# A change to a kernel

A Trainium2 kernel in Tile for eight cores. Each change is traced through the code before it is run; then its result is given, and at the end why.

## The inputs

From the reference program:

~~~python
kernel_name = 'mk_seq_preln_d1_jaxref_r8_8ba3ef'
~~~

The reference program's inputs, by name, type and shape, before any split over the cores:

~~~text
L0_attn_x: bfloat16 [4, 1024, 128]
L0_attn_Wq: bfloat16 [128, 128]
L0_attn_bq: bfloat16 [128]
L0_attn_Wk: bfloat16 [128, 128]
L0_attn_bk: bfloat16 [128]
L0_attn_Wv: bfloat16 [128, 128]
L0_attn_bv: bfloat16 [128]
L0_attn_Wo: bfloat16 [128, 128]
L0_attn_bo: bfloat16 [128]
L0_ffn_Wg: bfloat16 [128, 8]
L0_ffn_Ws1: bfloat16 [128, 256]
L0_ffn_Ws3: bfloat16 [128, 256]
L0_ffn_Ws2: bfloat16 [256, 128]
L0_ffn_We1: bfloat16 [8, 128, 256]
L0_ffn_We3: bfloat16 [8, 128, 256]
L0_ffn_We2: bfloat16 [8, 256, 128]
~~~

## The kernel

This version passes the check below.

~~~python
from contextlib import ExitStack
import ml_dtypes
import numpy as np
from concourse import bass, mybir
BF = mybir.dt.bfloat16
FH = mybir.dt.float16
F32 = mybir.dt.float32
ACT = mybir.ActivationFunctionType
ALU = mybir.AluOpType
ENG = mybir.EngineType
EPS = 1e-5
H, NS = 16, 4
MASKED = -60000.0
SCALE = 1.0 / float(np.sqrt(8.0))
def input_shard_spec():
    return {"L0_attn_x": (("core_a", "core_b"), None, None)}
def kernel(tc, ins, outs):
    nc = tc.nc
    out = outs[0]
    x = ins["L0_attn_x"]
    pid = nc.partition_id()
    par = nc.snap(pid & 1)
    k = np.arange(128)[:, None]
    i = np.arange(64)[None, :]
    masks = np.stack([np.where(k <= 2 * i + p, 0.0, MASKED) for p in range(2)], 0).astype(np.float16)
    mask_d = nc.inline_tensor(masks, name="causal_masks")
    hm = np.zeros((128, H, 128), np.float16)
    for h in range(H):
        hm[8 * h : 8 * h + 8, h, :] = 1.0
    hm_d = nc.inline_tensor(hm, name="head_masks")
    eyes = np.stack([np.eye(128, dtype=ml_dtypes.bfloat16).view(np.float16), np.eye(128, dtype=np.float16)], 1)
    id_d = nc.inline_tensor(eyes, name="idents_bf_fh")
    sel = np.zeros((8, 8, 128), np.float16)
    for e in range(8):
        sel[e, e, :] = 1.0
    sel_d = nc.inline_tensor(sel, name="expert_sel")
    with ExitStack() as st:
        cp = st.enter_context(tc.sbuf_pool(name="const", bufs=1))
        wk = st.enter_context(tc.sbuf_pool(name="work", bufs=2))
        pp = st.enter_context(tc.sbuf_pool(name="probs", bufs=8))
        sm = st.enter_context(tc.sbuf_pool(name="small", bufs=4))
        ff = st.enter_context(tc.sbuf_pool(name="ffn", bufs=4))
        psS = st.enter_context(tc.psum_pool(name="psS", bufs=2))
        psA = st.enter_context(tc.psum_pool(name="psA", bufs=1))
        fb = st.enter_context(tc.sbuf_pool(name="ffnb", bufs=18))
        tl = st.enter_context(tc.sbuf_pool(name="tail", bufs=10))
        psH = st.enter_context(tc.psum_pool(name="psH", bufs=2))
        x_sb = cp.tile([128, 8, 128], BF, name="x_sb")
        xv = x[0].rearrange("(s p) d -> p s d", p=128)
        idents = cp.tile([128, 2, 128], FH, name="idents")
        ident, idh = idents[:, 0, :].bitcast(BF), idents[:, 1, :]
        wraw = cp.tile([128, 4, 128], BF, name="wraw")
        bqk = cp.tile([128, 2], BF, name="bqk")
        hmask = cp.tile([128, H, 128], FH, name="hmask")
        bvo = cp.tile([128, 2, 128], BF, name="bvo")
        cmask = cp.tile([128, 64], FH, name="cmask")
        xq = cp.tile([128, NS, 128], BF, name="xq")
        wg = cp.tile([128, 8], BF, name="wg")
        esel = cp.tile([8, 8, 128], FH, name="esel")
        w1 = cp.tile([128, 9, 256], BF, name="w1")
        w3 = cp.tile([128, 9, 256], BF, name="w3")
        w2 = cp.tile([128, 9, 2, 128], BF, name="w2")
        def attn_in(nm):
            return ins["L0_attn_" + nm]
        def ffn_in(nm):
            return ins["L0_ffn_" + nm]
        nc.sync.dma_start(out=x_sb[:, 0:2, :], in_=xv[:, 0:2, :])
        nc.scalar.dma_start(out=idents[:], in_=id_d[:, :, :])
        nc.sync.dma_start(out=wraw[:, 0, :], in_=attn_in("Wq")[:, :])
        nc.scalar.dma_start(out=wraw[:, 1, :], in_=attn_in("Wk")[:, :])
        nc.sync.dma_start(out=hmask[:, 0:8, :], in_=hm_d[:, 0:8, :])
        nc.sync.dma_start(out=bqk[:, 0:1], in_=attn_in("bq")[:, None])
        nc.sync.dma_start(out=bqk[:, 1:2], in_=attn_in("bk")[:, None])
        nc.gpsimd.dma_start(out=cmask[:], in_=mask_d[bass.ds(par, 1), :, :].rearrange("o k i -> (o k) i"))
        nc.sync.dma_start(out=x_sb[:, 2:4, :], in_=xv[:, 2:4, :])
        nc.sync.dma_start(out=wraw[:, 2, :], in_=attn_in("Wv")[:, :])
        nc.sync.dma_start(out=bvo[:, 0, :], in_=attn_in("bv")[None, :].to_broadcast([128, 128]))
        nc.sync.dma_start(out=hmask[:, 8:16, :], in_=hm_d[:, 8:16, :])
        nc.sync.dma_start(out=x_sb[:, 4:8, :], in_=xv[:, 4:8, :])
        nc.sync.dma_start(out=wraw[:, 3, :], in_=attn_in("Wo")[:, :])
        nc.sync.dma_start(out=bvo[:, 1, :], in_=attn_in("bo")[None, :].to_broadcast([128, 128]))
        nc.gpsimd.dma_start(
            out=xq[:], in_=x[0].rearrange("(j p t) d -> p j t d", p=128, t=2)[:, :, bass.ds(par, 1), :].rearrange("p j t d -> p j (t d)")
        )
        nc.sync.dma_start(out=wg[:], in_=ffn_in("Wg")[:, :])
        nc.sync.dma_start(out=esel[:], in_=sel_d[:, :, :])
        nc.sync.dma_start(out=w1[:, 8, :], in_=ffn_in("Ws1")[:, :])
        nc.sync.dma_start(out=w3[:, 8, :], in_=ffn_in("Ws3")[:, :])
        nc.sync.dma_start(out=w2[:, 8], in_=ffn_in("Ws2").rearrange("(c f) d -> f c d", f=128))
        nc.sync.dma_start(out=w1[:, 0:8, :], in_=ffn_in("We1").rearrange("e d f -> d e f"))
        nc.sync.dma_start(out=w3[:, 0:8, :], in_=ffn_in("We3").rearrange("e d f -> d e f"))
        for c in range(2):
            nc.sync.dma_start(out=w2[:, 0:8, c, :], in_=ffn_in("We2").rearrange("e (c f) d -> c f e d", f=128)[c])
        nhalf = cp.tile([128, 8], F32, name="nhalf")
        vaug = cp.tile([128, 8, H, 9], BF, name="vaug")
        bqkf = cp.tile([128, 2], F32, name="bqkf")
        idf = cp.tile([128, 128], F32, name="idf")
        wT = cp.tile([128, 3, 128], BF, name="wT")
        woT = cp.tile([128, 128], F32, name="woT")
        epst = cp.tile([128, 1], F32, name="epst")
        xn = cp.tile([128, 8, 128], FH, name="xn")
        xT = cp.tile([128, 8, 128], FH, name="xT")
        kT = cp.tile([128, 8, 128], FH, name="kT")
        qm = [cp.tile([128, H, 128], FH, name=f"qm{j}") for j in range(NS)]
        mv = cp.tile([128, 8, 2], F32, name="mv")
        rstd = cp.tile([128, 8], F32, name="rstd")
        xb = cp.tile([128, NS, 128], F32, name="xb")
        osb = [cp.tile([128, 128], BF, name=f"osb{j}") for j in range(NS)]
        every = [cp.tile([128, 8, 128], BF, name=f"every{j}") for j in range(NS)]
        xTq = xT[:].rearrange("p s t -> p (s t)").rearrange("p (j i t) -> p j i t", j=NS, t=2)
        sched = tc.manual_schedule(engines={ENG.PE, ENG.Activation, ENG.DVE, ENG.Pool})
        st.enter_context(sched)
        qs = {}
        def bn(src, mvt):
            stt = sm.tile([128, 6], F32, name="bnst")
            nc.vector.bn_stats(stt[:], src)
            nc.vector.bn_aggr(mvt, stt[:])
        def p_stats(j):
            stt = sm.tile([128, 2, 6], F32, name="bnst2")
            for n in range(2):
                nc.vector.bn_stats(stt[:, n, :], x_sb[:, 2 * j + n, :])
            for n in range(2):
                nc.vector.bn_aggr(mv[:, 2 * j + n, :], stt[:, n, :])
        def p_rstd_pool(j):
            sl = slice(2 * j, 2 * j + 2)
            ve = sm.tile([128, 2], F32, name="ve")
            nc.vector.tensor_scalar_add(ve[:], mv[:, sl, 1], EPS)
            nc.gpsimd.tensor_tensor(rstd[:, sl], ve[:], nhalf[:, 0:2], ALU.pow)
        def p_xn(j, eng):
            for s in (2 * j, 2 * j + 1):
                eng.tensor_scalar(xn[:, s, :], x_sb[:, s, :], mv[:, s, 0:1], rstd[:, s : s + 1], ALU.subtract, ALU.mult)
        def p_xT_mm(j):
            pt = psH.tile([128, 2, 128], FH, tag="hg", name="pt")
            for s in (2 * j, 2 * j + 1):
                nc.tensor.transpose(pt[:, s - 2 * j, :], xn[:, s, :], idh)
            return pt
        def p_xT_cp(j, pt):
            nc.vector.tensor_copy(xT[:, 2 * j : 2 * j + 2, :], pt[:])
        def p_qk_mm(j):
            pk = psH.tile([128, 512], F32, tag="hg", name="pk")
            nc.tensor.matmul(pk[:, 0:128], wT[:, 0, :], xTq[:, j, :, bass.ds(par, 1)], start=True, stop=True)
            nc.tensor.matmul(pk[:, 256:512], wT[:, 1, :], xT[:, 2 * j : 2 * j + 2, :], start=True, stop=True)
            return pk
        def p_qk_cp(j, pk):
            q = wk.tile([128, 128], FH, name="q")
            qs[j] = q
            nc.vector.tensor_scalar_add(q[:], pk[:, 0:128], bqkf[:, 0:1])
            kp = pk[:, 256:512].rearrange("p (s t) -> p s t", s=2)
            kt = kT[:, 2 * j : 2 * j + 2, :]
            if j == 0:
                nc.scalar.activation(kt, kp, ACT.Identity, bias=bqkf[:, 1:2])
            else:
                nc.vector.tensor_scalar_add(kt, kp, bqkf[:, 1:2])
        def p_qm(j, eng, h0, n):
            eng.tensor_tensor(qm[j][:, h0 : h0 + n, :], qs[j][:].unsqueeze(1).to_broadcast([128, n, 128]), hmask[:, h0 : h0 + n, :], ALU.mult)
        def p_v_mm(j):
            pv_ = psH.tile([128, 2, 128], F32, tag="hg", name="pvp")
            for s in (2 * j, 2 * j + 1):
                nc.tensor.matmul(pv_[:, s - 2 * j, :], xT[:, s, :], wT[:, 2, :], start=True, stop=True)
            return pv_
        def p_v_cp(j, pv_):
            for s in (2 * j, 2 * j + 1):
                nc.vector.tensor_tensor(
                    vaug[:, s, :, 0:8],
                    pv_[:, s - 2 * j, :].rearrange("p (h d) -> p h d", h=H),
                    bvo[:, 0, :].rearrange("p (h d) -> p h d", h=H),
                    ALU.add,
                )
        def p_wT_mm(n):
            pw = psH.tile([128, 128], BF, tag="hg", name="pw")
            nc.tensor.transpose(pw[:], wraw[:, n, :], ident)
            return pw
        def p_wT_cp(n, pw):
            nc.vector.tensor_copy(woT[:] if n == 3 else wT[:, n, :], pw[:])
        units = []
        for j in range(NS):
            order = [2 * j, 2 * j + 1] + list(range(2 * j))
            for kb in order:
                if kb == 2 * j + 1:
                    units.append((j, kb, list(range(16)), 64))
                else:
                    units.append((j, kb, list(range(8)), 0))
                    units.append((j, kb, list(range(8, 16)), 0))
        n_u = len(units)
        s_tiles, p_tiles, pv_t = {}, {}, {}
        last_of = {j: max(u for u in range(n_u) if units[u][0] == j) for j in range(NS)}
        pv_left = {j: sum(len(un[2]) for un in units if un[0] == j) for j in range(NS)}
        pv_first = {j: True for j in range(NS)}
        def e_qk(u):
            j, kb, heads, c0 = units[u]
            n = len(heads)
            s = psS.tile([128, 1024], F32, tag="S", name="S")
            s_tiles[u] = s
            for g in range(2):
                hs = heads[g * n // 2 : (g + 1) * n // 2]
                m = kb >= 2 * j
                nc.tensor.matmul(
                    s[:, 512 * g : 512 * (g + 1)], kT[:, kb, :], qm[j][:, hs[0] : hs[-1] + 1, c0:128], start=True, stop=not m
                )
                if m:
                    sv = s[:, 512 * g : 512 * (g + 1)].rearrange("p (h q) -> p h q", h=n // 2)[:, :, 0:64]
                    nc.tensor.matmul(sv, idh, cmask[:].unsqueeze(1).to_broadcast([128, n // 2, 64]), start=False, stop=True)
        def e_exp(u):
            j, kb, heads, c0 = units[u]
            n, w = len(heads), 128 - c0
            p = pp.tile([128, n, w], BF, tag="P", name="P")
            p_tiles[u] = p
            nc.scalar.activation(p[:], s_tiles.pop(u)[:].rearrange("p (h q) -> p h q", h=n), ACT.Exp, scale=SCALE)
        def e_pv(u):
            j, kb, heads, c0 = units[u]
            if j not in pv_t:
                pv_t[j] = psA.tile([128, H, 9], F32, tag="pv", name="pv")
            p = p_tiles.pop(u)
            for a, h in enumerate(heads):
                pv_left[j] -= 1
                nc.tensor.matmul(
                    pv_t[j][c0:128, h, :], p[:, a, :], vaug[:, kb, h, :], start=pv_first[j], stop=pv_left[j] == 0, skip_group_check=True
                )
                pv_first[j] = False
        x1s, x2Ts, ys = {}, {}, {}
        def misc(shape, dt, name):
            return psA.tile(shape, dt, tag="misc", name=name)
        def g_post(j):
            pv = pv_t[j]
            rl = sm.tile([128, H], F32, name="rl")
            nc.vector.reciprocal(rl[:], pv[:, :, 8])
            a = wk.tile([128, H, 8], F32, name="a")
            nc.vector.tensor_tensor(a[:], pv[:, :, 0:8], rl[:].unsqueeze(2).to_broadcast([128, H, 8]), ALU.mult)
            yield
            pt = misc([128, 128], F32, "pat")
            nc.tensor.transpose(pt[:], a[:].rearrange("p h d -> p (h d)"), idf[:])
            yield
            aT = wk.tile([128, 128], F32, name="aT")
            nc.vector.tensor_copy(aT[:], pt[:])
            po = misc([128, 128], F32, "po")
            nc.tensor.matmul(po[:], aT[:], woT[:], start=True, stop=True)
            yield
            x1 = wk.tile([128, 128], F32, name="x1")
            x1s[j] = x1
            nc.vector.tensor_tensor(x1[:], po[:], xb[:, j, :], ALU.add)
            mv2 = sm.tile([128, 2], F32, name="mv2")
            bn(x1[:], mv2[:])
            ve = sm.tile([128, 1], F32, name="ve2")
            nc.vector.tensor_scalar_add(ve[:], mv2[:, 1:2], EPS)
            r2 = sm.tile([128, 1], F32, name="r2")
            nc.gpsimd.tensor_tensor(r2[:], ve[:], nhalf[:, 0:1], ALU.pow)
            yield
            xn2 = wk.tile([128, 128], FH, name="xn2")
            nc.vector.tensor_scalar(xn2[:], x1[:], mv2[:, 0:1], r2[:], ALU.subtract, ALU.mult)
            pt2 = misc([128, 128], FH, "pt2")
            nc.tensor.transpose(pt2[:], xn2[:], idh)
            yield
            x2T = wk.tile([128, 9, 128], FH, name="x2T")
            x2Ts[j] = x2T
            nc.vector.tensor_copy(x2T[:, 8, :], pt2[:])
            pg = misc([128, 8], F32, "pg")
            pgs[j] = pg
            nc.tensor.matmul(pg[:], x2T[:, 8, :], wg[:], start=True, stop=True)
            yield
        pgs = {}
        def e_gate(j):
            th = sm.tile([128, 8], F32, name="th")
            nc.scalar.activation(th[:], pgs[j][:], ACT.Tanh, scale=0.5)
            return th
        def e_topk(th):
            g = sm.tile([128, 8], F32, name="g")
            nc.vector.tensor_scalar(g[:], th[:], 0.5, 0.5, ALU.mult, ALU.add)
            m8 = sm.tile([128, 8], F32, name="m8")
            nc.vector.max(m8[:], g[:])
            den = sm.tile([128, 1], F32, name="den")
            nc.vector.memset(m8[:, 2:8], -1.0)
            nc.vector.tensor_tensor(den[:], m8[:, 0:1], m8[:, 1:2], ALU.add)
            rest = sm.tile([128, 8], F32, name="rest")
            nc.vector.match_replace(rest[:], m8[:], g[:], 0.0)
            rden = sm.tile([128, 1], F32, name="rden")
            nc.vector.reciprocal(rden[:], den[:])
            seln = sm.tile([128, 8], F32, name="seln")
            nc.vector.tensor_tensor(seln[:], g[:], rest[:], ALU.subtract)
            wgt = sm.tile([128, 8], FH, name="wgt")
            nc.vector.tensor_scalar(wgt[:], seln[:], rden[:], None, ALU.mult)
            return wgt
        def e_wgt_mm(wgt):
            pwt = misc([8, 128], FH, "pwt")
            nc.tensor.transpose(pwt[:], wgt[:], idh)
            return pwt
        def e_wgt_cp(pwt):
            wgT = sm.tile([8, 128], FH, name="wgT")
            nc.vector.tensor_copy(wgT[:], pwt[:])
            return wgT
        def e_wx_mm(wgT, c):
            pb = psH.tile([128, 4, 128], F32, tag="hg", name="pb")
            for e in range(4):
                nc.tensor.matmul(pb[:, e, :], esel[:, 4 * c + e, :], wgT[:], start=True, stop=True)
            return pb
        def e_wx(j, pb, c):
            x2T = x2Ts[j]
            nc.vector.tensor_tensor(x2T[:, 4 * c : 4 * c + 4, :], pb[:], x2T[:, 8, :].unsqueeze(1).to_broadcast([128, 4, 128]), ALU.mult)
        def g_route(j):
            th = e_gate(j)
            yield
            pwt = e_wgt_mm(e_topk(th))
            yield
            wgT = e_wgt_cp(pwt)
            pb = e_wx_mm(wgT, 0)
            yield
            e_wx(j, pb, 0)
            pb = e_wx_mm(wgT, 1)
            yield
            e_wx(j, pb, 1)
        def mm_h(o, j, e):
            for f in range(2):
                nc.tensor.matmul(o[:, f, :], w1[:, e, 128 * f : 128 * f + 128], x2Ts[j][:, 8, :], start=True, stop=True)
        def mm_g(o, j, e):
            for f in range(2):
                nc.tensor.matmul(o[:, f, :], w3[:, e, 128 * f : 128 * f + 128], x2Ts[j][:, e, :], start=True, stop=True)
        def mm_y(j, b, e, first, last):
            for f in range(2):
                nc.tensor.matmul(ys[j][:], b[:, f, :], w2[:, e, f, :], start=first and f == 0, stop=last and f == 1)
        ORDER = (8, 0, 1, 2, 3, 4, 5, 6, 7)
        prods = {}
        def f_mm(j, e):
            hg = psH.tile([128, 2, 2, 128], F32, tag="hg", name="hg")
            mm_h(hg[:, 0], j, e)
            mm_g(hg[:, 1], j, e)
            return hg
        def f_tanh(hg):
            t = ff.tile([128, 2, 128], BF, name="t")
            nc.scalar.activation(t[:], hg[:, 0], ACT.Tanh, scale=0.5)
            return t
        def f_prod(j, e, hg, t):
            a = ff.tile([128, 2, 128], BF, name="fa")
            nc.vector.scalar_tensor_tensor(a[:], t[:], 1.0, hg[:, 0], ALU.add, ALU.mult)
            b = fb.tile([128, 2, 128], BF, name="fb")
            nc.vector.tensor_tensor(b[:], a[:], hg[:, 1], ALU.mult)
            prods[j, e] = b[:]
        def e_out(j, k):
            nc.vector.scalar_tensor_tensor(osb[j][:], ys[j][:], k, x1s[j][:], ALU.mult, ALU.add)
        def wide_h(s, j, es):
            for n, e in enumerate(es):
                mm_h(s[:, n], j, e)
        def wide_g(s, j, es):
            for n, e in enumerate(es):
                mm_g(s[:, n], j, e)
        def wide_silu(h, es):
            a = tl.tile([128, len(es), 2, 128], BF, tag="tsilu", name="tsilu")
            nc.scalar.activation(a[:], h[:, 0 : len(es)], ACT.Silu)
            return a
        def wide_prod(a, g, j, es, k):
            b = tl.tile([128, len(es), 2, 128], BF, tag="tprod", name="tprod")
            nc.vector.scalar_tensor_tensor(b[:], a[:], k, g[:, 0 : len(es)], ALU.mult, ALU.mult)
            for n, e in enumerate(es):
                prods[j, e] = b[:, n]
        def wide_tile():
            s = psS.tile([128, 2, 2, 2, 128], F32, tag="S", name="S")
            return s[:, 0], s[:, 1]
        def tail(j, jp, left):
            jobs = [left[n : n + 2] for n in range(0, len(left), 2)]
            post = g_post(j)
            def job(es):
                h, g = wide_tile()
                wide_h(h, jp, es)
                wide_g(g, jp, es)
                return es, g, wide_silu(h, es)
            def job_end(es, g, a):
                wide_prod(a, g, jp, es, 2.0)
            next(post)
            live = [job(es) for es in jobs[:2]]
            next(post)
            next(post)
            next(post)
            for jb in live:
                job_end(*jb)
            live = [job(es) for es in jobs[2:]]
            next(post)
            for jb in live:
                job_end(*jb)
            next(post)
            th = e_gate(j)
            hg = psH.tile([128, 2, 1, 2, 128], F32, tag="hg", name="hg8")
            mm_h(hg[:, 0, 0], j, 8)
            mm_g(hg[:, 1, 0], j, 8)
            pairs = [[0, 1], [2, 3], [4, 5], [6, 7]]
            silu = [None] * 4
            h_t, g_t = [None] * 4, [None] * 4
            a8 = wide_silu(hg[:, 0], [8])
            for n in range(2):
                h_t[n], g_t[n] = wide_tile()
                wide_h(h_t[n], j, pairs[n])
                silu[n] = wide_silu(h_t[n], pairs[n])
            if jp is not None:
                ys[jp] = psA.tile([128, 128], F32, tag="pv", name="y_prev")
                for e in ORDER:
                    mm_y(jp, prods[jp, e], e, e == 8, e == 7)
            wgt = e_topk(th)
            pwt = e_wgt_mm(wgt)
            e_out(jp, 1.0 / 6.0)
            send(jp)
            wide_prod(a8, hg[:, 1], j, [8], 1.0)
            wgT = e_wgt_cp(pwt)
            for c in range(2):
                e_wx(j, e_wx_mm(wgT, c), c)
            h_t[2] = psA.tile([128, 2, 2, 128], F32, tag="pv", name="h45")[:]
            wide_h(h_t[2], j, pairs[2])
            silu[2] = wide_silu(h_t[2], pairs[2])
            ys[j] = misc([128, 128], F32, "y")
            mm_y(j, prods[j, 8], 8, True, False)
            for n in range(4):
                if n == 2:
                    g_t[2] = psH.tile([128, 2, 2, 128], F32, tag="hg", name="g45")[:]
                wide_g(g_t[n], j, pairs[n])
                wide_prod(silu[n], g_t[n], j, pairs[n], 1.0)
                if n == 0:
                    h_t[3], g_t[3] = wide_tile()
                    wide_h(h_t[3], j, pairs[3])
                    silu[3] = wide_silu(h_t[3], pairs[3])
                if n > 0:
                    for e in pairs[n - 1]:
                        mm_y(j, prods[j, e], e, False, False)
            for e in pairs[3]:
                mm_y(j, prods[j, e], e, False, e == 7)
            e_out(j, 1.0 / 3.0)
        ov = out.rearrange("b (j p t) d -> j p b t d", j=NS, t=2)
        def send(j):
            inc = cc.remote_dma_broadcast_einops(every[j][:], osb[j][:], remote_sem=cc.sems[j], repeat="R p f -> S p R f")
            cc.wait_inc(cc.sems[j], inc, acquire=[every[j][:]])
            nc.sync.dma_start(out=ov[j], in_=every[j][:].rearrange("p (b t) d -> p b t d", t=2))
        cc = st.enter_context(tc.collective(replica_groups=[list(range(8))], shared_outs=[e[:] for e in every], sems=NS))
        warm = cp.tile([128, 512], FH, name="warm")
        nc.vector.memset(warm[:], 0.0)
        nc.vector.memset(epst[:], EPS)
        nc.gpsimd.memset(nhalf[:], -0.5)
        nc.gpsimd.memset(vaug[:, :, :, 8:9], 1.0)
        nc.gpsimd.tensor_copy(idf[:], ident)
        wps = psA.tile([128, 512], F32, tag="misc", name="wps")
        def warm_up(n):
            for _ in range(n):
                nc.tensor.matmul(wps[:], warm[:, 0:128], warm[:], start=True, stop=True)
        warm_up(3)
        p_stats(0)
        sd = sm.tile([128, 2], F32, name="sd")
        nc.scalar.activation(sd[:], mv[:, 0:2, 1], ACT.Sqrt, bias=epst[:])
        nc.vector.reciprocal(rstd[:, 0:2], sd[:])
        pw = psH.tile([128, 2, 128], BF, tag="hg", name="pwqk")
        for n in range(2):
            nc.tensor.transpose(pw[:, n, :], wraw[:, n, :], ident)
        warm_up(1)
        nc.scalar.copy(wT[:, 0:2, :], pw[:])
        nc.scalar.preload_act_table(ACT.Exp)
        p_xn(0, nc.vector)
        pt = p_xT_mm(0)
        warm_up(1)
        p_xT_cp(0, pt)
        p_stats(1)
        p_rstd_pool(1)
        nc.vector.tensor_copy(bqkf[:], bqk[:])
        pk = p_qk_mm(0)
        warm_up(2)
        p_qk_cp(0, pk)
        p_qm(0, nc.vector, 0, 4)
        p_qm(0, nc.vector, 4, 4)
        e_qk(0)
        p_qm(0, nc.vector, 8, 8)
        p_xn(1, nc.vector)
        e_qk(1)
        pw = p_wT_mm(2)
        pt = p_xT_mm(1)
        p_wT_cp(2, pw)
        p_xT_cp(1, pt)
        pk = p_qk_mm(1)
        pvp = p_v_mm(0)
        p_qk_cp(1, pk)
        p_qm(1, nc.vector, 0, 4)
        p_qm(1, nc.vector, 4, 4)
        p_v_cp(0, pvp)
        def g_prologue():
            p_stats(2)
            p_rstd_pool(2)
            p_qm(1, nc.vector, 8, 8)
            pw = p_wT_mm(3)
            yield
            p_wT_cp(3, pw)
            p_xn(2, nc.vector)
            pvp = p_v_mm(1)
            nc.gpsimd.tensor_tensor(xb[:], xq[:], bvo[:, 1, :].unsqueeze(1).to_broadcast([128, NS, 128]), ALU.add)
            yield
            p_v_cp(1, pvp)
            pt = p_xT_mm(2)
            yield
            p_xT_cp(2, pt)
            pk = p_qk_mm(2)
            p_stats(3)
            p_rstd_pool(3)
            yield
            p_qk_cp(2, pk)
            pvp = p_v_mm(2)
            p_qm(2, nc.gpsimd, 0, 4)
            yield
            p_qm(2, nc.gpsimd, 4, 4)
            p_v_cp(2, pvp)
            p_xn(3, nc.vector)
            pt = p_xT_mm(3)
            yield
            p_qm(2, nc.gpsimd, 8, 4)
            p_xT_cp(3, pt)
            pk = p_qk_mm(3)
            yield
            p_qm(2, nc.gpsimd, 12, 4)
            p_qk_cp(3, pk)
            pvp = p_v_mm(3)
            yield
            p_v_cp(3, pvp)
            for g in range(0, H, 4):
                p_qm(3, nc.gpsimd, g, 4)
                yield
        pros, posts = [g_prologue()], []
        def step(queue):
            while queue:
                if next(queue[0], "end") != "end":
                    return True
                queue.pop(0)
            return False
        todo = []
        def g_slot_post(j):
            yield from g_post(j)
            yield from g_route(j)
            todo.extend((j, e) for e in ORDER)
        RATE = [1 + (u % 3 == 0) for u in range(n_u)]
        pend_pv, flight, y_jobs = [], [], []
        for u in range(n_u):
            e_exp(u)
            ts = [(j, e, hg, f_tanh(hg)) for j, e, hg in flight]
            if 2 <= u + 1 < n_u:
                e_qk(u + 1)
            fresh = any(w >= 0 and units[w][0] != units[u][0] for w in (u - 1, u - 2))
            pend_pv.append((u + (2 if fresh or u < 8 else 1), u))
            for dl, v in sorted(pend_pv):
                if dl <= u:
                    e_pv(v)
                    pend_pv.remove((dl, v))
                    if pv_left[units[v][0]] == 0 and units[v][0] < NS - 1:
                        posts.append(g_slot_post(units[v][0]))
                        next(posts[-1])
            if y_jobs:
                j = y_jobs[0]
                if j not in ys:
                    ys[j] = misc([128, 128], F32, "y")
                    for e in ORDER[:5]:
                        mm_y(j, prods[j, e], e, e == 8, False)
                else:
                    for e in ORDER[5:]:
                        mm_y(j, prods[j, e], e, False, e == 7)
                    e_out(j, 1.0 / 6.0)
                    send(j)
                    y_jobs.pop(0)
            else:
                step(posts)
            for j, e, hg, t in ts:
                f_prod(j, e, hg, t)
                if e == 7:
                    y_jobs.append(j)
            step(pros)
            flight = []
            for _ in range(RATE[u] if u < n_u - 1 else 0):
                if todo:
                    j, e = todo.pop(0)
                    flight.append((j, e, f_mm(j, e)))
        nc.scalar.preload_act_table_set("silu_and_others")
        for dl, v in sorted(pend_pv):
            e_pv(v)
        assert not posts and not y_jobs and all(j == NS - 2 for j, e in todo), (len(posts), y_jobs, todo)
        tail(NS - 1, NS - 2, [e for j, e in todo])
        send(NS - 1)
~~~

## The check

Each version is built for the chip and then run in the instruction-level simulator with its race detector on. The run must end, and the outputs must be finite and agree with the reference within bounds. A version can fail by a data race, a semaphore race, a deadlock, NaN or inf, wrong values, a read of memory that it has not written, or a refusal by the build. The simulator fills memory that was never written with NaN and refuses most reads of bytes that still belong to an earlier tile. Tile gives a tile its slot at its first write; tiles of one tag take their slots in the order in which the code first writes them, while other ready work may be reordered; a deadlock over slots is found when the kernel is built. The race detector takes semaphore waits and drains, with what follows from them, as order. Queue order serves between TensorE's matmuls and transposes, except in the row-tile case below; on another engine it does not order a compute instruction's write after an earlier compute instruction's read, whatever the distance. It also counts as data races, when nothing orders them, two engines on one PSUM bank and 32-partition quadrant, reads included; two matmuls from different row tiles of one tiling mode into one bank and quadrant; and two Pool instructions in which different Q7 cores both read or both write the same 16 partitions, the cores being counted from each operand's start partition. A wait on an engine's compute instruction covers its earlier compute instructions. Most reads of SBUF or PSUM bytes last written under another tensor's name are refused, padding included.

## Change 1, to the kernel above

~~~diff
--- before.py
+++ after.py
@@ -18,8 +18,8 @@
     nc = tc.nc
     out = outs[0]
     x = ins["L0_attn_x"]
-    pid = nc.partition_id()
-    par = nc.snap(pid & 1)
+    par = nc.gpsimd.partition_id() & 1
+    par_pe = {}
     k = np.arange(128)[:, None]
     i = np.arange(64)[None, :]
     masks = np.stack([np.where(k <= 2 * i + p, 0.0, MASKED) for p in range(2)], 0).astype(np.float16)
@@ -138,7 +138,7 @@
             nc.vector.tensor_copy(xT[:, 2 * j : 2 * j + 2, :], pt[:])
         def p_qk_mm(j):
             pk = psH.tile([128, 512], F32, tag="hg", name="pk")
-            nc.tensor.matmul(pk[:, 0:128], wT[:, 0, :], xTq[:, j, :, bass.ds(par, 1)], start=True, stop=True)
+            nc.tensor.matmul(pk[:, 0:128], wT[:, 0, :], xTq[:, j, :, bass.ds(par_pe[0], 1)], start=True, stop=True)
             nc.tensor.matmul(pk[:, 256:512], wT[:, 1, :], xT[:, 2 * j : 2 * j + 2, :], start=True, stop=True)
             return pk
         def p_qk_cp(j, pk):
@@ -223,90 +223,92 @@
         def g_post(j):
             pv = pv_t[j]
             rl = sm.tile([128, H], F32, name="rl")
-            nc.vector.reciprocal(rl[:], pv[:, :, 8])
             a = wk.tile([128, H, 8], F32, name="a")
-            nc.vector.tensor_tensor(a[:], pv[:, :, 0:8], rl[:].unsqueeze(2).to_broadcast([128, H, 8]), ALU.mult)
-            yield
+            yield [
+                lambda: nc.vector.reciprocal(rl[:], pv[:, :, 8]),
+                lambda: nc.vector.tensor_tensor(a[:], pv[:, :, 0:8], rl[:].unsqueeze(2).to_broadcast([128, H, 8]), ALU.mult),
+            ]
             pt = misc([128, 128], F32, "pat")
             nc.tensor.transpose(pt[:], a[:].rearrange("p h d -> p (h d)"), idf[:])
-            yield
+            yield None
             aT = wk.tile([128, 128], F32, name="aT")
-            nc.vector.tensor_copy(aT[:], pt[:])
+            yield [lambda: nc.vector.tensor_copy(aT[:], pt[:])]
             po = misc([128, 128], F32, "po")
             nc.tensor.matmul(po[:], aT[:], woT[:], start=True, stop=True)
-            yield
+            yield None
             x1 = wk.tile([128, 128], F32, name="x1")
             x1s[j] = x1
-            nc.vector.tensor_tensor(x1[:], po[:], xb[:, j, :], ALU.add)
             mv2 = sm.tile([128, 2], F32, name="mv2")
-            bn(x1[:], mv2[:])
+            stt = sm.tile([128, 6], F32, name="bnst")
             ve = sm.tile([128, 1], F32, name="ve2")
-            nc.vector.tensor_scalar_add(ve[:], mv2[:, 1:2], EPS)
+            yield [
+                lambda: nc.vector.tensor_tensor(x1[:], po[:], xb[:, j, :], ALU.add),
+                lambda: nc.vector.bn_stats(stt[:], x1[:]),
+                lambda: nc.vector.bn_aggr(mv2[:], stt[:]),
+                lambda: nc.vector.tensor_scalar_add(ve[:], mv2[:, 1:2], EPS),
+            ]
             r2 = sm.tile([128, 1], F32, name="r2")
             nc.gpsimd.tensor_tensor(r2[:], ve[:], nhalf[:, 0:1], ALU.pow)
-            yield
+            yield None
             xn2 = wk.tile([128, 128], FH, name="xn2")
-            nc.vector.tensor_scalar(xn2[:], x1[:], mv2[:, 0:1], r2[:], ALU.subtract, ALU.mult)
+            yield [lambda: nc.vector.tensor_scalar(xn2[:], x1[:], mv2[:, 0:1], r2[:], ALU.subtract, ALU.mult)]
             pt2 = misc([128, 128], FH, "pt2")
             nc.tensor.transpose(pt2[:], xn2[:], idh)
-            yield
+            yield None
             x2T = wk.tile([128, 9, 128], FH, name="x2T")
             x2Ts[j] = x2T
-            nc.vector.tensor_copy(x2T[:, 8, :], pt2[:])
+            yield [lambda: nc.vector.tensor_copy(x2T[:, 8, :], pt2[:])]
             pg = misc([128, 8], F32, "pg")
             pgs[j] = pg
             nc.tensor.matmul(pg[:], x2T[:, 8, :], wg[:], start=True, stop=True)
-            yield
-        pgs = {}
+            yield None
+        pgs, ths = {}, {}
         def e_gate(j):
-            th = sm.tile([128, 8], F32, name="th")
-            nc.scalar.activation(th[:], pgs[j][:], ACT.Tanh, scale=0.5)
-            return th
-        def e_topk(th):
+            ths[j] = sm.tile([128, 8], F32, name="th")
+            nc.scalar.activation(ths[j][:], pgs.pop(j)[:], ACT.Tanh, scale=0.5)
+        def topk(th):
             g = sm.tile([128, 8], F32, name="g")
-            nc.vector.tensor_scalar(g[:], th[:], 0.5, 0.5, ALU.mult, ALU.add)
             m8 = sm.tile([128, 8], F32, name="m8")
-            nc.vector.max(m8[:], g[:])
             den = sm.tile([128, 1], F32, name="den")
-            nc.vector.memset(m8[:, 2:8], -1.0)
-            nc.vector.tensor_tensor(den[:], m8[:, 0:1], m8[:, 1:2], ALU.add)
             rest = sm.tile([128, 8], F32, name="rest")
-            nc.vector.match_replace(rest[:], m8[:], g[:], 0.0)
             rden = sm.tile([128, 1], F32, name="rden")
-            nc.vector.reciprocal(rden[:], den[:])
             seln = sm.tile([128, 8], F32, name="seln")
-            nc.vector.tensor_tensor(seln[:], g[:], rest[:], ALU.subtract)
             wgt = sm.tile([128, 8], FH, name="wgt")
-            nc.vector.tensor_scalar(wgt[:], seln[:], rden[:], None, ALU.mult)
-            return wgt
-        def e_wgt_mm(wgt):
+            return wgt, [
+                lambda: nc.vector.tensor_scalar(g[:], th[:], 0.5, 0.5, ALU.mult, ALU.add),
+                lambda: nc.vector.max(m8[:], g[:]),
+                lambda: nc.vector.memset(m8[:, 2:8], -1.0),
+                lambda: nc.vector.tensor_tensor(den[:], m8[:, 0:1], m8[:, 1:2], ALU.add),
+                lambda: nc.vector.match_replace(rest[:], m8[:], g[:], 0.0),
+                lambda: nc.vector.reciprocal(rden[:], den[:]),
+                lambda: nc.vector.tensor_tensor(seln[:], g[:], rest[:], ALU.subtract),
+                lambda: nc.vector.tensor_scalar(wgt[:], seln[:], rden[:], None, ALU.mult),
+            ]
+        def g_route(j):
+            wgt, ops = topk(ths[j])
+            yield ops
             pwt = misc([8, 128], FH, "pwt")
             nc.tensor.transpose(pwt[:], wgt[:], idh)
-            return pwt
-        def e_wgt_cp(pwt):
+            yield None
             wgT = sm.tile([8, 128], FH, name="wgT")
-            nc.vector.tensor_copy(wgT[:], pwt[:])
-            return wgT
-        def e_wx_mm(wgT, c):
-            pb = psH.tile([128, 4, 128], F32, tag="hg", name="pb")
-            for e in range(4):
-                nc.tensor.matmul(pb[:, e, :], esel[:, 4 * c + e, :], wgT[:], start=True, stop=True)
-            return pb
-        def e_wx(j, pb, c):
+            yield [lambda: nc.vector.tensor_copy(wgT[:], pwt[:])]
             x2T = x2Ts[j]
-            nc.vector.tensor_tensor(x2T[:, 4 * c : 4 * c + 4, :], pb[:], x2T[:, 8, :].unsqueeze(1).to_broadcast([128, 4, 128]), ALU.mult)
-        def g_route(j):
-            th = e_gate(j)
-            yield
-            pwt = e_wgt_mm(e_topk(th))
-            yield
-            wgT = e_wgt_cp(pwt)
-            pb = e_wx_mm(wgT, 0)
-            yield
-            e_wx(j, pb, 0)
-            pb = e_wx_mm(wgT, 1)
-            yield
-            e_wx(j, pb, 1)
+            for c in range(2):
+                pb = misc([128, 4, 128], F32, "pb")
+                for e in range(4):
+                    nc.tensor.matmul(pb[:, e, :], esel[:, 4 * c + e, :], wgT[:], start=True, stop=True)
+                yield None
+                yield [
+                    lambda pb=pb, c=c: nc.vector.tensor_tensor(
+                        x2T[:, 4 * c : 4 * c + 4, :], pb[:], x2T[:, 8, :].unsqueeze(1).to_broadcast([128, 4, 128]), ALU.mult
+                    )
+                ]
+                todo.extend((j, e) for e in range(4 * c, 4 * c + 4))
+            yield None
+        def run(gen):
+            for r in gen:
+                for op in r or ():
+                    op()
         def mm_h(o, j, e):
             for f in range(2):
                 nc.tensor.matmul(o[:, f, :], w1[:, e, 128 * f : 128 * f + 128], x2Ts[j][:, 8, :], start=True, stop=True)
@@ -329,10 +331,12 @@
             return t
         def f_prod(j, e, hg, t):
             a = ff.tile([128, 2, 128], BF, name="fa")
-            nc.vector.scalar_tensor_tensor(a[:], t[:], 1.0, hg[:, 0], ALU.add, ALU.mult)
             b = fb.tile([128, 2, 128], BF, name="fb")
-            nc.vector.tensor_tensor(b[:], a[:], hg[:, 1], ALU.mult)
             prods[j, e] = b[:]
+            return [
+                lambda: nc.vector.scalar_tensor_tensor(a[:], t[:], 1.0, hg[:, 0], ALU.add, ALU.mult),
+                lambda: nc.vector.tensor_tensor(b[:], a[:], hg[:, 1], ALU.mult),
+            ]
         def e_out(j, k):
             nc.vector.scalar_tensor_tensor(osb[j][:], ys[j][:], k, x1s[j][:], ALU.mult, ALU.add)
         def wide_h(s, j, es):
@@ -356,6 +360,10 @@
         def tail(j, jp, left):
             jobs = [left[n : n + 2] for n in range(0, len(left), 2)]
             post = g_post(j)
+            def stage():
+                for op in next(post):
+                    op()
+                next(post)
             def job(es):
                 h, g = wide_tile()
                 wide_h(h, jp, es)
@@ -363,19 +371,21 @@
                 return es, g, wide_silu(h, es)
             def job_end(es, g, a):
                 wide_prod(a, g, jp, es, 2.0)
-            next(post)
+            stage()
             live = [job(es) for es in jobs[:2]]
-            next(post)
-            next(post)
-            next(post)
+            stage()
+            stage()
             for jb in live:
                 job_end(*jb)
-            live = [job(es) for es in jobs[2:]]
-            next(post)
-            for jb in live:
+            live = [job(es) for es in jobs[2:4]]
+            stage()
+            for jb in live[:1]:
                 job_end(*jb)
-            next(post)
-            th = e_gate(j)
+            stage()
+            for jb in live[1:]:
+                job_end(*jb)
+            assert len(jobs) <= 4
+            e_gate(j)
             hg = psH.tile([128, 2, 1, 2, 128], F32, tag="hg", name="hg8")
             mm_h(hg[:, 0, 0], j, 8)
             mm_g(hg[:, 1, 0], j, 8)
@@ -387,18 +397,17 @@
                 h_t[n], g_t[n] = wide_tile()
                 wide_h(h_t[n], j, pairs[n])
                 silu[n] = wide_silu(h_t[n], pairs[n])
-            if jp is not None:
-                ys[jp] = psA.tile([128, 128], F32, tag="pv", name="y_prev")
-                for e in ORDER:
-                    mm_y(jp, prods[jp, e], e, e == 8, e == 7)
-            wgt = e_topk(th)
-            pwt = e_wgt_mm(wgt)
+            route = g_route(j)
+            for op in next(route):
+                op()
+            next(route)
+            ys[jp] = psA.tile([128, 128], F32, tag="pv", name="y_prev")
+            for e in ORDER:
+                mm_y(jp, prods[jp, e], e, e == 8, e == 7)
+            wide_prod(a8, hg[:, 1], j, [8], 1.0)
+            run(route)
             e_out(jp, 1.0 / 6.0)
             send(jp)
-            wide_prod(a8, hg[:, 1], j, [8], 1.0)
-            wgT = e_wgt_cp(pwt)
-            for c in range(2):
-                e_wx(j, e_wx_mm(wgT, c), c)
             h_t[2] = psA.tile([128, 2, 2, 128], F32, tag="pv", name="h45")[:]
             wide_h(h_t[2], j, pairs[2])
             silu[2] = wide_silu(h_t[2], pairs[2])
@@ -432,10 +441,12 @@
         nc.gpsimd.memset(vaug[:, :, :, 8:9], 1.0)
         nc.gpsimd.tensor_copy(idf[:], ident)
         wps = psA.tile([128, 512], F32, tag="misc", name="wps")
-        def warm_up(n):
+        def warm_up(n, w=512):
             for _ in range(n):
-                nc.tensor.matmul(wps[:], warm[:, 0:128], warm[:], start=True, stop=True)
-        warm_up(3)
+                nc.tensor.matmul(wps[:, 0:w], warm[:, 0:128], warm[:, 0:w], start=True, stop=True)
+        warm_up(4)
+        par_pe[0] = nc.tensor.partition_id() & 1
+        warm_up(1)
         p_stats(0)
         sd = sm.tile([128, 2], F32, name="sd")
         nc.scalar.activation(sd[:], mv[:, 0:2, 1], ACT.Sqrt, bias=epst[:])
@@ -443,18 +454,18 @@
         pw = psH.tile([128, 2, 128], BF, tag="hg", name="pwqk")
         for n in range(2):
             nc.tensor.transpose(pw[:, n, :], wraw[:, n, :], ident)
-        warm_up(1)
+            warm_up(3, 128)
         nc.scalar.copy(wT[:, 0:2, :], pw[:])
         nc.scalar.preload_act_table(ACT.Exp)
         p_xn(0, nc.vector)
         pt = p_xT_mm(0)
-        warm_up(1)
+        warm_up(4, 128)
         p_xT_cp(0, pt)
         p_stats(1)
         p_rstd_pool(1)
         nc.vector.tensor_copy(bqkf[:], bqk[:])
         pk = p_qk_mm(0)
-        warm_up(2)
+        warm_up(4)
         p_qk_cp(0, pk)
         p_qm(0, nc.vector, 0, 4)
         p_qm(0, nc.vector, 4, 4)
@@ -475,71 +486,80 @@
         def g_prologue():
             p_stats(2)
             p_rstd_pool(2)
-            p_qm(1, nc.vector, 8, 8)
+            yield [lambda: p_qm(1, nc.vector, 8, 8)]
             pw = p_wT_mm(3)
-            yield
-            p_wT_cp(3, pw)
-            p_xn(2, nc.vector)
+            yield None
+            yield [lambda: p_wT_cp(3, pw), lambda: p_xn(2, nc.vector)]
             pvp = p_v_mm(1)
             nc.gpsimd.tensor_tensor(xb[:], xq[:], bvo[:, 1, :].unsqueeze(1).to_broadcast([128, NS, 128]), ALU.add)
-            yield
-            p_v_cp(1, pvp)
+            yield None
+            yield [lambda: p_v_cp(1, pvp)]
             pt = p_xT_mm(2)
-            yield
-            p_xT_cp(2, pt)
+            yield None
+            yield [lambda: p_xT_cp(2, pt), lambda: p_stats(3), lambda: p_rstd_pool(3)]
             pk = p_qk_mm(2)
-            p_stats(3)
-            p_rstd_pool(3)
-            yield
-            p_qk_cp(2, pk)
+            yield None
+            yield [lambda: p_qk_cp(2, pk)]
+            p_qm(2, nc.gpsimd, 0, 4)
             pvp = p_v_mm(2)
-            p_qm(2, nc.gpsimd, 0, 4)
-            yield
+            yield None
             p_qm(2, nc.gpsimd, 4, 4)
-            p_v_cp(2, pvp)
-            p_xn(3, nc.vector)
+            yield [lambda: p_v_cp(2, pvp), lambda: p_xn(3, nc.vector)]
             pt = p_xT_mm(3)
-            yield
+            yield None
             p_qm(2, nc.gpsimd, 8, 4)
-            p_xT_cp(3, pt)
+            yield [lambda: p_xT_cp(3, pt)]
             pk = p_qk_mm(3)
-            yield
+            yield None
             p_qm(2, nc.gpsimd, 12, 4)
-            p_qk_cp(3, pk)
+            yield [lambda: p_qk_cp(3, pk)]
             pvp = p_v_mm(3)
-            yield
-            p_v_cp(3, pvp)
+            yield None
+            yield [lambda: p_v_cp(3, pvp)]
             for g in range(0, H, 4):
                 p_qm(3, nc.gpsimd, g, 4)
-                yield
-        pros, posts = [g_prologue()], []
-        def step(queue):
-            while queue:
-                if next(queue[0], "end") != "end":
-                    return True
-                queue.pop(0)
-            return False
+                yield None
+                yield []
+            yield None
         todo = []
         def g_slot_post(j):
             yield from g_post(j)
+            todo.append((j, 8))
             yield from g_route(j)
-            todo.extend((j, e) for e in ORDER)
-        RATE = [1 + (u % 3 == 0) for u in range(n_u)]
-        pend_pv, flight, y_jobs = [], [], []
+        def resume(queue):
+            while queue:
+                r = next(queue[0], "end")
+                if r != "end":
+                    return r
+                queue.pop(0)
+            return None
+        def weave(streams):
+            streams = [list(x) for x in streams if x]
+            while streams:
+                for x in streams:
+                    x.pop(0)()
+                streams = [x for x in streams if x]
+        pros, posts = [g_prologue()], []
+        pend_pv, flight, cooked, y_jobs = [], [], [], []
         for u in range(n_u):
             e_exp(u)
-            ts = [(j, e, hg, f_tanh(hg)) for j, e, hg in flight]
+            ready = cooked
+            cooked = [(j, e, hg, f_tanh(hg)) for j, e, hg in flight]
+            for j in list(pgs):
+                e_gate(j)
             if 2 <= u + 1 < n_u:
                 e_qk(u + 1)
             fresh = any(w >= 0 and units[w][0] != units[u][0] for w in (u - 1, u - 2))
             pend_pv.append((u + (2 if fresh or u < 8 else 1), u))
+            streams = []
             for dl, v in sorted(pend_pv):
                 if dl <= u:
                     e_pv(v)
                     pend_pv.remove((dl, v))
                     if pv_left[units[v][0]] == 0 and units[v][0] < NS - 1:
                         posts.append(g_slot_post(units[v][0]))
-                        next(posts[-1])
+                        first = True
+            free = not y_jobs
             if y_jobs:
                 j = y_jobs[0]
                 if j not in ys:
@@ -549,24 +569,38 @@
                 else:
                     for e in ORDER[5:]:
                         mm_y(j, prods[j, e], e, False, e == 7)
-                    e_out(j, 1.0 / 6.0)
-                    send(j)
-                    y_jobs.pop(0)
+                    streams.append([lambda j=j: e_out(j, 1.0 / 6.0)])
+            elif posts:
+                r = resume(posts)
+                streams.append(r)
+            done = []
+            for j, e, hg, t in ready:
+                streams.append(f_prod(j, e, hg, t))
+                if e == 7:
+                    done.append(j)
+            streams.append(resume(pros))
+            weave(streams)
+            if free:
+                if posts:
+                    resume(posts)
+            elif y_jobs[0] in ys and len(streams) and ys.get(y_jobs[0]) and (y_jobs[0], "half") in prods:
+                send(y_jobs[0])
+                y_jobs.pop(0)
             else:
-                step(posts)
-            for j, e, hg, t in ts:
-                f_prod(j, e, hg, t)
-                if e == 7:
-                    y_jobs.append(j)
-            step(pros)
+                prods[y_jobs[0], "half"] = True
+            resume(pros)
+            y_jobs.extend(done)
             flight = []
-            for _ in range(RATE[u] if u < n_u - 1 else 0):
-                if todo:
-                    j, e = todo.pop(0)
-                    flight.append((j, e, f_mm(j, e)))
+            if todo and u < n_u - 2:
+                j, e = todo.pop(0)
+                flight.append((j, e, f_mm(j, e)))
         nc.scalar.preload_act_table_set("silu_and_others")
         for dl, v in sorted(pend_pv):
             e_pv(v)
+        assert not flight
+        for j, e, hg, t in cooked:
+            for op in f_prod(j, e, hg, t):
+                op()
         assert not posts and not y_jobs and all(j == NS - 2 for j, e in todo), (len(posts), y_jobs, todo)
         tail(NS - 1, NS - 2, [e for j, e in todo])
         send(NS - 1)
~~~

### Trace

**Step 1, the hunks in order.**
- `par` becomes `nc.gpsimd.partition_id() & 1`. `par_pe[0]` is made on TensorE after four warm-up matmuls and indexes `xTq` in `p_qk_mm`.
- `g_post` now yields lists of DVE lambdas, alternating with `yield None`.
- `e_gate` fills `ths[j]` and pops `pgs`; `topk` returns ops.
- `g_route` puts `pb` in `misc` (tag "misc", `psA`, bufs=1) instead of `psH` tag "hg". It extends `todo` by halves.
- `f_prod` returns two ops.
- `tail` uses `stage()` and `run(route)`.
- The warm-up counts and widths change.
- `g_prologue` is split into ops/None pairs.
- The main loop gets `resume`, `weave` and `cooked`. It runs one expert per slot, and `next(posts[-1])` is gone.

**Step 2, parity registers.** Who uses `par`? Only the `cmask` and `xq` loads, both `nc.gpsimd.dma_start`, so a Pool value serves them. `par_pe[0]` is assigned before the first `p_qk_mm(0)`, and its reader is a TensorE matmul. Producer and reader share an engine in both cases.

**Step 3, warm-up.** `wps[:, 0:w]` with w=128 or 512 stays in one bank. `warm` is fully memset. In the pwqk loop, `warm_up(3, 128)` writes `wps` in "misc" while the transposes write "hg", so the banks differ. The last `wps` write precedes the first other misc tile, `pat`, and all writers are on PE. This closes.

**Step 4, prologue pairs.** Each trip u calls `resume(pros)` twice, once before and once after `weave`. The yields, numbered from 1, are ops at odd and None at even positions: u=0 takes 1 and 2, u=4 takes 9 (`p_qk_cp(2)`) and 10, u=7 takes 15 (`p_qk_cp(3)`), and u=8 takes 17 (`p_v_cp(3)`). The g loop then keeps parity with `yield None; yield []`. Late-bound `pw`, `pt`, `pk` and `pvp` are called in `weave` before the generator runs on.
There is one twist: at yield 7 the lambda reads `pt`, and `pk = p_qk_mm(2)` comes after, so this is sound. `p_qm(2, ..)` at resume 10 follows `qs[2]`. The first `e_qk(10)` is at u=9, and the last part of qm[2] is at u=7. qm[3] is finished by u=12, and `e_qk(21)` is at u=20. Fine.

**Step 5, units.** Unit counts per j are 3, 7, 11 and 15, so n_u=36. j=0 has u 0-2, j=1 has 3-9, j=2 has 10-20 and j=3 has 21-35. Unit 2 has deadline 4 (u<8), so posts[j=0] starts at u=4. Unit 9 is not fresh, so its deadline is 10, and the j=1 generator is appended at u=10.

**Step 6, the first generator by hand.** One slot takes two yields. `g_post` has 10 yields: u=4 takes 1,2 (reciprocal, `pat`), u=5 aT/`po`, u=6 x1/r2, u=7 xn2/`pt2`, u=8 x2T/`pg`. At u=9 the loop top runs `e_gate(0)`. Then come `todo.append((0,8))`, the topk ops and `pwt`. u=10 is wgT/`pb` c=0. u=11 is the multiply for c=0, then todo gets 0..3 and `pb` c=1. u=12 is the multiply for c=1, then todo gets 4..7 and the final None. `ths[0]` exists before `topk(ths[0])`.

**Step 7, does the lost `next(posts[-1])` block "pv"?** The j=1 generator waits behind j=0 and yields its reciprocal only at u=13. `e_pv(10)` is fresh with deadline 12, so PE writes `pv_t[2]` into the single "pv" slot at u=12, before the DVE reads of `pv_t[1]` in program text. PE must wait for DVE at u=13. Does DVE need PE work behind that wait? At u=12 and the start of u=13, DVE handles `pb` c=1 (PE, u=11) and the f_prod of a flight from u=10. The posts stream comes first in `weave` at u=13. `exp(13)` needs `e_qk(13)`, issued at u=12 before `e_pv`. So PE stalls, with no cycle here.

**Step 8, flights.** One expert goes out per slot end: (0,8) at u=9, none at u=10, (0,0) at u=11, (0,1) at 12, (0,2) at 13, (0,3) at 14, (0,4) at 15, (0,5) at 16, (0,6) at 17, (0,7) at 18. The flight of u is cooked at u+1 and is `ready` at u+2. Two "hg" tiles are then live, and the third, written at the end of u, takes the slot whose product ran in the weave of u. That closes. (0,7) is ready at u=20, so `done=[0]`, and `y_jobs.extend(done)` happens at the end of u=20.

**Step 9, where is the j=1 generator then?** It takes yields 1,2 at u=13, 3,4 at 14, 5,6 at 15, 7,8 at 16, 9,10 at 17, 11,12 (topk/`pwt`) at 18, 13,14 (wgT/`pb` c=0) at 19, and 15,16 at 20. The second resume of u=20 runs `pb = misc([128, 4, 128], F32, "pb")` for c=1, its four matmuls, and `yield None`. Its reader is the lambda of yield 17, not yet issued.

**Step 10, u=21 onward.** `y_jobs` is [0], so the `elif posts` branch is skipped and `free` is False. `ys[0] = misc([128, 128], F32, "y")` is first written by `mm_y` for ORDER[:5]. The misc pool has one slot, held by `pb` c=1 until DVE multiplies it. The else branch sets `prods[0, "half"]`. At u=22 the remaining `mm_y` and `e_out(0)` are issued, then `send(0)` and the pop. Only at u=23 does `resume(posts)` yield the multiply that reads `pb` c=1.

**Step 11, is that a cycle?** Order on DVE: `e_out(0)` at u=22, then the `pb` multiply at u=23. `tc.manual_schedule(engines={ENG.PE, ENG.Activation, ENG.DVE, ENG.Pool})` holds PE and DVE in written order. `e_out(0)` reads `ys[0]`, so it waits for `mm_y`. `mm_y` waits for the slot of `pb`. The release of `pb` waits for the multiply, which stands behind `e_out(0)`. The ring closes. Unlike step 7, the blocking reader sits behind a consumer of the blocked write. The former `pb` lived in "hg", so a pause there left no misc tile pending.

**Step 12, remaining places.** In `tail`, `pwt` is written before `y_prev`, which uses "pv". `run(route)` reads each misc tile before the next one, and `ys[j]` comes after. `cooked` is drained before `tail`. `x2T` has bufs=2 for j and j-1. Nothing there is met before the slot cycle.

**Step 13, weighing.** The cycle over the single "misc" slot at u=21 to 23 is fixed by the static trace and does not depend on timing. It would be found while the kernel is built. No earlier race or illegal operand was found. The forecast is a deadlock.

Verdict before the run: it deadlocks (chance of passing: 4 in 100).

### Result

The version deadlocked.

~~~text
concourse.bass_interp.DeadlockException: Deadlock detected!
Tile y_913 (needed by I-914, InstMatmult from kernel.py::320) is waiting for a slot of tag 'misc' of pool 'psA' (bufs=1); all of that tag's slots are held by pb_886.
If the tiles on a line above must be live at the same time, raise bufs= for their tag or give some of them another tag.
Core 0, ins I-915, InstMatmult from kernel.py::320 deadlocked waiting for instruction I-914, InstMatmult from kernel.py::320 to start in instruction I-915
Core 0, ins I-916, InstMatmult from kernel.py::320 deadlocked waiting for instruction I-915, InstMatmult from kernel.py::320 to start in instruction I-916
Core 0, ins I-929, InstMatmult from kernel.py::314 deadlocked waiting for instruction I-923, InstMatmult from kernels/tile_own_9
~~~

## Trying a fix

Steps 9 to 11 found this ring: `y_913` is `ys[0]`, refused to matmul I-914 at u=21; `pb_886`, the j=1 `pb` for c=1, holds the one "misc" slot. The y trips must issue the pending reader first on DVE, and resume the generator's next tile only after `e_out`.

~~~diff
--- before.py
+++ after.py
@@ -567,4 +567,5 @@
                     for e in ORDER[:5]:
                         mm_y(j, prods[j, e], e, e == 8, False)
+                    streams.append(resume(posts))
                 else:
                     for e in ORDER[5:]:
@@ -587,4 +588,6 @@
                 send(y_jobs[0])
                 y_jobs.pop(0)
+                if posts:
+                    resume(posts)
             else:
                 prods[y_jobs[0], "half"] = True
~~~

At u=21 the `pb` multiply leads the weave, so `mm_y` can follow; at u=22 the other half comes after `e_out(0)`. The j=2 generator starts at u=23, where `e_pv(21)` needs its reads. The y trips of j=1 become 30 and 31, splitting yields 15 and 16 safely. Five experts remain for `tail`, in three jobs. A race hidden until now is the main risk. Chance of passing: 83 in 100.

The patched version passed the check.

The run passes: the ring is gone with `pb` still in "misc", so the patch cures the fault, though it was not run on a chip. Neither edit was tested alone. It gives up the pause of `posts` during the y trips. The second `resume(posts)` relies on no generator joining an empty `posts` between two y trips; the code appends only at u=4, 10 and 21, and at u=21 job 1 is already queued.

## Why change 1 failed

The deciding rule is in the message and the code: with bufs=1, the next tile waits until the holder's reads and writes are done, and none of these may stand behind work that needs the next tile. The kernel before the change kept `pb` in "hg", and at its u=20 the copy of `pwt` had already emptied `misc` before `y` was written at u=21.

On a chip. The build stops while the instructions are being ordered, so no program exists and nothing reaches a chip.

The trace in hindsight. Steps 9 to 11 decided it, and they hold when recounted. The first message confirms holder and waiter, though not the trips; the patched version, whose added lines run only in the y trips, passes. One side remark is false: step 7 has DVE handle "the f_prod of a flight from u=10". No flight was issued at u=10, as step 8 itself says; u=11 finishes the flight of u=9, and u=13 that of u=11. The conclusion of step 7 stands. Step 12 dismisses the tail briefly; the failed build could not test that, but the patched version runs through `tail` and passes.

To carry over. When a tile moves to a bufs=1 tag and its producer and reader sit in separate generator stages, find every branch that can pause the generator between them, and check whether that branch writes another tile of the tag and puts work that needs it ahead of the pending reader. Writing the tile first in the text is not enough: the patched version still does so at u=21, and passes because the `pb` multiply comes before `e_out(0)` on DVE.
